# A change to a kernel

A Trainium2 kernel in raw Bass. Each change is traced through the code before it is run; then its result is given, and at the end why.

## The inputs

From the reference program:

~~~python
kernel_name = 'mk_lm_tower_d1_tok_ids768_r4_43e9fb'
~~~

The reference program's inputs, by name, type and shape:

~~~text
x: int32 [64, 128]
L0_tok_weight: float32 [50257, 192]
L0_attn_gate1: float32 []
L0_attn_in_proj_w: float32 [1030, 192]
L0_attn_conv_w: float32 [640, 4]
L0_attn_conv_b: float32 [640]
L0_attn_dt_bias: float32 [6]
L0_attn_A_log: float32 [6]
L0_attn_D: float32 [6]
L0_attn_norm_w: float32 [384]
L0_attn_out_proj_w: float32 [192, 384]
L0_ffn_Wsc: float32 [192, 4]
L0_ffn_bsc: float32 [4]
L0_ffn_W1c: float32 [4, 192, 768]
L0_ffn_b1c: float32 [4, 768]
L0_ffn_W2c: float32 [4, 768, 192]
L0_ffn_b2c: float32 [4, 192]
L0_ffn_Wsu: float32 [192, 4]
L0_ffn_bsu: float32 [4]
L0_ffn_W1u: float32 [4, 192, 768]
L0_ffn_b1u: float32 [4, 768]
L0_ffn_W2u: float32 [4, 768, 192]
L0_ffn_b2u: float32 [4, 192]
~~~

## The kernel

This version passes the check below. Parts that the changes do not touch are left out, as marked.

~~~python
from contextlib import ExitStack
import concourse.bass as bass
from concourse import mybir
F32 = mybir.dt.float32
I32 = mybir.dt.int32
BF16 = mybir.dt.bfloat16
ALU = mybir.AluOpType
ACT = mybir.ActivationFunctionType
AX = mybir.AxisListType
ds = bass.ds
P = 128
SEQS, L = 64, 128
NT = SEQS * L
D = 192
DB = D - P
GS = 4
NG = SEQS // GS
GL = GS * L
INNER, STATE, TAPS, HD = 384, 128, 4, 64
HEADS = INNER // HD
XBC = INNER + 2 * STATE
XT, ZT = XBC // P, INNER // P
PROJ = 2 * INNER + 2 * STATE + HEADS
F = 768
FC = F // P
FH = F // 2
NE = 4
CAP = NT // NE
LIST = NT
NLIST = NE * LIST + P
DUMMY = NT
UT = 4
TL = UT * P
TT = (NT // TL + NE, (NT - CAP) // TL + NE)
TS = NT // TL
BITS = 28
SEARCH = BITS // UT
LISTING = SEARCH + 2
CREDIT = 1
MAGIC = 12582912.0
QMAX, QEPS, LNEPS = 127.0, 1e-8, 1e-5
NO_SLOT = 40000.0
STEPS = dict(quant=4, clip=4, tap=10, dt0=1, soft=12, ssd=4, h1=2, pick1=2, pick2=11, find=6)
def wait(eng, sem, value):
    if not (isinstance(value, int) and value <= 0):
        eng.wait_ge(sem, value)
def wait_apart(eng, sem, value, marks):
    if not (isinstance(value, int) and value <= 0):
        eng.wait_ge(sem, value)
        if not isinstance(value, int):
            eng.sem_inc(marks, 1)
class Chain:
    def __init__(self, eng, sem, turn, steps):
        self.eng, self.sem, self.base, self.steps, self.n = eng, sem, turn * steps, steps, 0
    def __call__(self, ins, marks=None):
        self.n += 1
        ins.then_inc(self.sem, 1)
        if marks is None:
            self.eng.wait_ge(self.sem, self.base + self.n)
        else:
            wait_apart(self.eng, self.sem, self.base + self.n, marks)
    def end(self):
        assert self.n == self.steps, (self.n, self.steps)
def stages(i, u):
    it = 4 * i + u
    return [it - k if not isinstance(it, int) or 0 <= it - k < NG else None for k in range(5)]
def earlier(i, u, k):
    return 2 * i + (u - k) // 2
def pipeline(eng, body):
    for u in range(4):
        body(0, u)
    with eng.Fori(1, NG // 4) as i:
        for u in range(4):
            body(i, u)
    for u in range(4):
        body(NG // 4, u)
def build(nc, A, out):
    with ExitStack() as ctx:
        def sb(name, shape, dt=F32, c=ctx):
            return c.enter_context(nc.sbuf_tensor(name, shape, dt))
        def sem(name):
            return ctx.enter_context(nc.semaphore(name))
        def bank(name):
            return ctx.enter_context(nc.psum_tensor(name, [P, 512], F32))
        hr_dram = nc.dram_tensor("hr_dram", [NT + P, 2 * D], F32, kind="Internal").ap()
        list_c = nc.dram_tensor("list_c", [NLIST, 1], I32, kind="Internal").ap()
        list_u = nc.dram_tensor("list_u", [NLIST, 1], I32, kind="Internal").ap()
# ... lines 88 to 91 left out
        lt = sb("lt", [P, P])
        gt = sb("gt", [P, P])
        neghalf = sb("neghalf", [P, GS])
        fill = sb("fill", [P, NLIST // P], I32)
        zrow = sb("zrow", [P, 2 * D])
        tok = sb("tok", [P, SEQS], I32)
        xids = sb("xids", [P, SEQS + GS], I32)
        w4 = sb("w4", [P, NE])
        conf = sb("conf", [P, SEQS])
        ohc = sb("ohc", [P, SEQS, NE])
        ohu = sb("ohu", [P, SEQS, NE])
        acc = sb("acc", [P, GS + 1, NE])
        w1a = sb("w1a", [P, NE * F])
        w1b = sb("w1b", [P, NE * FH])
        w2s = sb("w2s", [P, NE * FC * D])
        b1s, b2s = sb("b1s", [P, NE * FC]), sb("b2s", [P, NE * D])
        turn_of = [sb(f"turn_of{m}", [1, 2, TT[m] + 1], I32) for m in range(2)]
        turns_n = [sb(f"turns_n{m}", [1, 1], I32) for m in range(2)]
        lst = sb("lst", [1, 4, NE])
        trow = sb("trow", [1, 4, TT[0] + 1])
        slot_u = sb("slot_u", [P, SEQS], I32)
        iota = sb("iota", [1, TT[0] + 1])
        base_e = sb("base_e", [1, NE])
        a = ctx.enter_context(ExitStack())
        win_a, win_b = sb("win_a", [P, PROJ], c=a), sb("win_b", [DB, PROJ], c=a)
        cw, cb = sb("cw", [P, XT, TAPS], c=a), sb("cb", [P, XT], c=a)
        wo = sb("wo", [P, ZT, D], c=a)
        nw, dskip = sb("nw", [P, ZT], c=a), sb("dskip", [P, ZT], c=a)
        dtb, nega = sb("dtb", [P, HEADS], c=a), sb("nega", [P, HEADS], c=a)
        gate = sb("gate", [P, 1], c=a)
        wr_a, wr_b, rb = sb("wr_a", [P, 2 * NE], c=a), sb("wr_b", [DB, 2 * NE], c=a), sb("rb", [P, 2 * NE], c=a)
        gidx = sb("gidx", [P, 2, GS], I32, c=a)
        gath = sb("gath", [P, 2, GS, D], c=a)
        h0 = sb("h0", [P, GS, D], c=a)
        xn = sb("xn", [P, GS, D], c=a)
        hx = sb("hx", [P, 4, GS, D], c=a)
        q1 = sb("q1", [P, 3, GS], c=a)
        st1, mv1 = sb("st1", [P, GS, 6], c=a), sb("mv1", [P, GS, 2], c=a)
        ve1, rstd1 = sb("ve1", [P, 2, GS], c=a), sb("rstd1", [P, 2, GS], c=a)
        xt_a, xt_b = sb("xt_a", [P, 2, GL], c=a), sb("xt_b", [DB, 2, GL], c=a)
        xbc = sb("xbc", [P, 2, XT, GL], c=a)
        zs = sb("zs", [P, 2, ZT, GL], c=a)
        dtr, dab, dtu = (sb(n, [P, 2, GS, HEADS], c=a) for n in ("dtr", "dab", "dtu"))
        dts, dta = sb("dts", [P, 2, GS, HEADS], c=a), sb("dta", [P, 2, GS, HEADS], c=a)
        sp1, sp2, sp3 = (sb(n, [P, GS, HEADS], c=a) for n in ("sp1", "sp2", "sp3"))
        seg_l = sb("seg_l", [P, 2, HEADS, P], c=a)
        dec = sb("dec", [P, 2, HEADS, P], c=a)
        mix = sb("mix", [P, 2, HEADS, P], c=a)
        cbm = sb("cbm", [P, P], c=a)
        xd = sb("xd", [P, 2, INNER], c=a)
        ybuf = sb("ybuf", [P, 2, ZT, GL], c=a)
        ysq = sb("ysq", [P, ZT, GL], c=a)
        ms, rs = sb("ms", [P, GS], c=a), sb("rs", [P, GS], c=a)
        hr = sb("hr", [P, 2, GS, 2 * D], c=a)
        st2, mv2 = sb("st2", [P, GS, 6], c=a), sb("mv2", [P, GS, 2], c=a)
        ve2, rstd2, nm2 = (sb(n, [P, GS], c=a) for n in ("ve2", "rstd2", "nm2"))
        x2t_a, x2t_b = sb("x2t_a", [P, GL], c=a), sb("x2t_b", [DB, GL], c=a)
        lg, dl, el, pk = (sb(n, [P, GS, 2, NE], c=a) for n in ("lg", "dl", "el", "pk"))
        oh = sb("oh", [P, GS, 2, NE], c=a)
        m8, e8, s8 = (sb(n, [P, GS, 2], c=a) for n in ("m8", "e8", "s8"))
        dst = sb("dst", [P, GS, NE], c=a)
        dest = sb("dest", [P, GS], c=a)
        desti, toki = sb("desti", [P, 2, GS], I32, c=a), sb("toki", [P, 2, GS], I32, c=a)
        a.close()
# ... lines 156 to 172 left out
        NC = NE * SEQS + NE
        cnt_a, cnt_b, ones_b, lt_b = (sb(n, [P, w], BF16) for n, w in (("cnt_a", NC), ("cnt_b", NC), ("ones_b", P), ("lt_b", P)))
        ht = sb("ht", [P, 2, F])
        osb = sb("osb", [P, UT, D])
        tp, mm0, mm1, sg0, sg1, cx, yb, misc = (bank(n) for n in ("tp", "mm0", "mm1", "sg0", "sg1", "cx", "yb", "misc"))
        mm = [mm0, mm1]
        hid, outp = ((mm0, mm1), (sg0, sg1)), (cx, yb)
        DTC, SQC, RTC, PFC, OUTC = 0, 32, 64, 96, 128
# ... lines 181 to 184 left out
        s_ve, s_rstd, s_xn, s_hx = sem("var1"), sem("rstd1_s"), sem("xn_s"), sem("hx_s")
        s_tr1, s_xt = sem("transposed1"), sem("xt_s")
        s_mm, s_ci, s_cv, s_xbc, s_z = sem("projected"), sem("conv_started"), sem("conv_done"), sem("xbc_s"), sem("z_s")
        s_zc = sem("z_copied")
        s_nm2, s_nr2 = sem("mean_times_rstd"), sem("shift2_s")
        s_dtp, s_dab, s_u, s_dt = sem("dt_projected"), sem("dt_abs"), sem("dt_exp"), sem("dt_s")
        s_sl, s_sg, s_e, s_cx, s_xd, s_m, s_yp, s_yd, s_y2 = (sem(n) for n in (
            "seg_left", "seg_sums", "decays", "cb_and_x", "xd_s", "mixed", "y_product", "y_read", "y_gated"))
        s_sq, s_sqa, s_ssq, s_ms, s_rs, s_o, s_h1, s_ve2, s_rstd2, s_xn2 = (sem(n) for n in (
            "y_squared", "y_squares_added", "y_sums", "mean_square", "rms", "out_product", "h1_s", "var2", "rstd2_s", "xn2_s"))
        s_tr2, s_x2t, s_rt, s_d, s_el, s_oh, s_pf, s_dest = (sem(n) for n in (
            "transposed2", "x2t_s", "routers", "logits", "router_exp", "one_hot", "prefixes", "dest_s"))
        s_st = [sem(f"stored{p}") for p in range(2)]
        s_sc = [sem(f"listed{p}") for p in range(2)]
        c_pool, c_sqa = sem("pool_chain"), sem("chain_squares")
        ch = {n: sem(f"chain_{n}") for n in STEPS}
        s_cmp, s_cnt, s_tab, s_slot = sem("compared"), sem("counted"), sem("tiles_listed"), sem("slots_found")
        s_s4 = sem("slot_copied")
        s_scd = sem("listed")
        s_su = [sem(f"listed_u{p}") for p in range(2)]
        s_dts, s_free = sem("dt_values"), sem("stage_a_done")
        marks_dve, marks_pe, marks_pool, marks_act, marks_sp = (
            sem(f"marks_{n}") for n in ("dve", "pe", "pool", "act", "sp"))
        c_setup, c_find = sem("chain_setup"), sem("chain_lists")
        block = ctx.enter_context(nc.Block())
        hr_by_seq = hr_dram[0:NT, :].rearrange("(b l) c -> l b c", l=L)
        n_wa = 16 * 16
        n_w = 16 * (2 + 4 * NE)
        def of_both(name):
            return [sem(f"{name}{m}") for m in range(2)]
        f_w, f_c, f_t, f_x, f_m1, f_ge, f_m2, f_r, f_o = (of_both(n) for n in (
            "turn_weights", "tile_ids_copied",
            "tile_transposed", "tile_x", "tile_hidden_product", "tile_gelu", "tile_out_product", "tile_rest", "tile_out"))
        f_id, f_g, f_s = ([[sem(f"{n}{m}_{u}") for u in range(UT)] for m in range(2)]
                          for n in ("tile_ids", "tile_gathered", "tile_scattered"))
        s_first = sem("first_mixture_done")
        def turn(i, body):
            for u in range(UT):
                body(i, u, i * UT + u)
        def turns(eng, m, body, start=1):
            n = 2 + eng.value_load(turns_n[m][0:1, 0:1], min_val=0, max_val=TT[m] - 2)
            with eng.Fori(start, TT[m]) as i:
                with eng.If(i < n):
                    turn(i, body)
            return n
        def load_biases(eng, to, names, done):
            for dst_, name in zip(to, names):
                eng.dma_start(dst_[:, :], A[name]).then_inc(done, 16)
        def load_expert(eng, e, to, names, done):
            w1a_, w1b_, w2_ = to
            w1, w2 = (A[n] for n in names)
            eng.dma_start(w1a_[:, ds(e * F, F)], w1[ds(e, 1), 0:P, :].rearrange("e p f -> p (e f)")).then_inc(done, 16)
            for n in range(2):
                eng.dma_start(w1b_[n * DB:(n + 1) * DB, ds(e * FH, FH)],
                              w1[ds(e, 1), P:D, n * FH:(n + 1) * FH].rearrange("e p f -> p (e f)")).then_inc(done, 16)
            eng.dma_start(w2_[:, ds(e * FC * D, FC * D)].rearrange("p (c n) -> p c n", c=FC),
                          w2[ds(e, 1), :, :].rearrange("e (c p) n -> p (e c) n", p=P)).then_inc(done, 16)
        def experts_sp(sp, m):
            sp.wait_ge(s_tab, m + 1)
            if m == 0:
                sp.wait_ge(s_fill, 48)
                for p in range(2):
                    sp.wait_ge(s_sc[p], 64 * (NG // 2))
            else:
                for p in range(2):
                    sp.wait_ge(s_su[p], 64 * (NG // 2))
                sp.wait_ge(s_first, 1)
            lists = (list_c, list_u)[m]
            def body(i, u, t):
                row = sp.value_load(turn_of[m][0:1, 0, ds(i, 1)], min_val=0, max_val=NLIST - TL)
                wait_apart(sp, f_c[m], UT * (i - 1) + u + 1, marks_sp)
                wait_apart(sp, f_g[m][u], 16 * (m + 1) * i, marks_sp)
                sp.dma_start(ids[:, u, :], lists[ds(row + u * P, P), :]).then_inc(f_id[m][u], 16)
            turn(0, body)
            turns(sp, m, body)
        @block.sync
        def _(sp):
            sp.dma_start(xids[:, 0:SEQS], A["x_t"]).then_inc(s_ids, 16)
            for dst_, src in (
                (win_a[:, :], A["w_in"][0:P, :]), (win_b[:, :], A["w_in"][P:D, :]),
                (cw[:, :, :], A["conv_w"].rearrange("(m p) k -> p m k", p=P)),
                (cb[:, :], A["conv_b"]),
                (dtb[:, :], A["dt_bias"]), (nega[:, :], A["a_log"]), (dskip[:, :], A["d_skip"]),
                (nw[:, :], A["norm_w"]), (gate[:, :], A["gate"]),
                (wo[:, :, :], A["w_out"].rearrange("(m p) n -> p m n", p=P)),
                (wr_a[:, :], A["w_route"][0:P, :]), (wr_b[:, :], A["w_route"][P:D, :]), (rb[:, :], A["b_route"]),
                (w4[:, :], A["w4"]), (iota[:, :], A["iota"]), (base_e[:, :], A["base_e"]),
            ):
                sp.dma_start(dst_, src).then_inc(s_wa, 16)
            sp.wait_ge(s_const, 1)
            for lst_ in (list_c, list_u):
                sp.dma_start(lst_.rearrange("(p n) o -> p (n o)", p=P), fill[:, :]).then_inc(s_fill, 16)
            sp.dma_start(hr_dram[NT:NT + P, :], zrow[:, :]).then_inc(s_fill, 16)
            sp.wait_ge(s_xn, 1)
            load_biases(sp, (b1s, b2s), ("b1c", "b2c"), s_wc)
            for e in range(NE):
                load_expert(sp, e, (w1a, w1b, w2s), ("w1c", "w2c"), s_wc)
            def body(i, u):
                g = stages(i, u)[3]
                if g is not None:
                    sp.wait_ge(s_xn2, g + 1)
                    sp.dma_start(hr_by_seq[:, ds(GS * g, GS), :], hr[:, (u + 1) % 2, :, :]).then_inc(s_st[(u + 1) % 2], 16)
            pipeline(sp, body)
            experts_sp(sp, 0)
            experts_sp(sp, 1)
        @block.gpsimd
        def _(pool):
            chain = [0]
            def link(ins):
                chain[0] += 1
                ins.then_inc(c_pool, 1)
                pool.wait_ge(c_pool, chain[0])
# ... lines 297 to 315 left out
            def gather(g, u):
                p = u % 2
                wait_apart(pool, s_ve, g - 1, marks_pool)
                nc.gpsimd.tensor_copy(gidx[:, p, :], xids[:, ds(GS * g, GS)]).then_inc(s_idx, 1)
                wait_apart(pool, s_idx, g + 1, marks_pool)
                for j in range(GS):
                    nc.gpsimd.indirect_dma_start(
                        out=gath[:, p, j, :], out_offset=None, in_=A["table"][:, :],
                        in_offset=bass.IndirectOffsetOnAxis(ap=gidx[:, p, j:j + 1], axis=0)).then_inc(s_gath[p], 16)
            def body(i, u):
                g1, g2, g3, g4, g5 = stages(i, u)
                def seg_left(g, p, j):
                    wait_apart(pool, s_dt, g + 1, marks_pool)
                    wait_apart(pool, s_sg, GS * g + j - 1, marks_pool)
                    nc.gpsimd.tensor_tensor(seg_l[:, j % 2, :, :], le[:, :].unsqueeze(1).broadcast_to([P, HEADS, P]),
                                            dta[:, p, j, :].unsqueeze(2).broadcast_to([P, HEADS, P]),
                                            ALU.mult).then_inc(s_sl, 1)
                def gate_y(j):
                    if g3 is None:
                        return
                    p, js = u % 2, slice(j * L, (j + 1) * L)
                    if j == 0:
                        wait_apart(pool, s_z, g3 + 1, marks_pool)
                        wait_apart(pool, s_zc, ZT * (g3 + 1), marks_pool)
                    wait_apart(pool, s_yd, GS * g3 + j + 1, marks_pool)
                    nc.gpsimd.tensor_tensor(ybuf[:, p, :, js], ybuf[:, p, :, js], zs[:, p, :, js], ALU.mult).then_inc(s_y2, 1)
                if g4 is not None:
                    wait_apart(pool, s_sq, g4 + 1, marks_pool)
# ... lines 344 to 397 left out
            pipeline(pool, body)
            def list_dropped(i, p, half):
                g = 2 * i + p
                if half == 0:
                    wait_apart(pool, s_su[p], 64 * i, marks_pool)
                    nc.gpsimd.tensor_copy(slot4[:, p, :], slot_u[:, ds(GS * g, GS)])
                    nc.gpsimd.tensor_copy(tok4[:, p, :], tok[:, ds(GS * g, GS)]).then_inc(s_s4, 1)
                    wait_apart(pool, s_s4, g + 1, marks_pool)
                for j in range(GS // 2 * half, GS // 2 * (half + 1)):
                    nc.gpsimd.indirect_dma_start(
                        out=list_u[:, :], out_offset=bass.IndirectOffsetOnAxis(ap=slot4[:, p, j:j + 1], axis=0),
                        in_=tok4[:, p, j:j + 1], in_offset=None,
                        bounds_check=NE * LIST - 1, oob_is_err=False).then_inc(s_su[p], 16)
            def experts(m):
                def gather_tile(i, u, t):
                    wait_apart(pool, f_id[m][u], 16 * (i + 1), marks_pool)
                    wait_apart(pool, f_r[m], t - UT + 1, marks_pool)
                    wait_apart(pool, f_t[m], t - UT + 1, marks_pool)
                    nc.gpsimd.indirect_dma_start(
                        out=xg[:, u, :], out_offset=None, in_=hr_dram[:, :],
                        in_offset=bass.IndirectOffsetOnAxis(ap=ids[:, u, :], axis=0)).then_inc(f_g[m][u], 16)
                    if m == 1:
                        nc.gpsimd.indirect_dma_start(
                            out=og[:, u, :], out_offset=None, in_=out_rows,
                            in_offset=bass.IndirectOffsetOnAxis(ap=ids[:, u, :], axis=0),
                            bounds_check=NT - 1, oob_is_err=False).then_inc(f_g[m][u], 16)
                def scatter_tile(u, t):
                    wait_apart(pool, f_o[m], t + 1, marks_pool)
                    wait_apart(pool, f_c[m], t + 1, marks_pool)
                    nc.gpsimd.indirect_dma_start(
                        out=out_rows, out_offset=bass.IndirectOffsetOnAxis(ap=ids_s[:, u, :], axis=0),
                        in_=osb[:, u, :], in_offset=None, bounds_check=NT - 1, oob_is_err=False).then_inc(f_s[m][u], 16)
                def keep_numbers(u, t, i):
                    wait_apart(pool, f_s[m][u], 16 * i, marks_pool)
                    nc.gpsimd.tensor_copy(ids_s[:, u, :], ids[:, u, :]).then_inc(f_c[m], 1)
                def body(i, u, t, between=None):
                    if not (isinstance(t, int) and t < 1):
                        keep_numbers((u - 1) % UT, t - 1, i if u else i - 1)
                    gather_tile(i, u, t)
                    if between is not None:
                        between()
                    if not (isinstance(t, int) and t < UT):
                        scatter_tile(u, t - UT)
                def listing_turn(i):
                    for u in range(UT):
                        body(i, u, i * UT + u, lambda: list_dropped(i - LISTING, u // 2, u % 2))
                turn(0, body)
                turn(1, body)
                if m == 0:
# ... lines 447 to 453 left out
                    for g in range(TS - LISTING, NG // 2):
                        for k in range(4):
                            list_dropped(g, k // 2, k % 2)
                else:
                    n = turns(pool, m, body, 2)
                keep_numbers(UT - 1, UT * n - 1, n - 1)
# ... lines 460 to 470 left out
        def _(act):
            act.wait_ge(s_wa, n_wa)
            nc.scalar.activation(nega[:, :], nega[:, :], ACT.Exp).then_inc(s_pe_, 1)
            nc.scalar.activation(gate[:, :], gate[:, :], ACT.Exp, scale=-1.0).then_inc(s_sig, 1)
            def body(i, u):
                g1, g2, g3, g4, g5 = stages(i, u)
                def decays(j):
                    if g3 is None:
                        return
                    act.wait_ge(s_sg, GS * g3 + j + 1)
                    wait(act, s_m, GS * g3 + j - 1)
                    nc.scalar.activation(dec[:, j % 2, 0:3, :], sg0[:, 0:3 * P].rearrange("p (h s) -> p h s", h=3), ACT.Exp)
                    nc.scalar.activation(dec[:, j % 2, 3:6, :], sg1[:, 0:3 * P].rearrange("p (h s) -> p h s", h=3),
                                         ACT.Exp).then_inc(s_e, 1)
                def start(m):
# ... lines 486 to 488 left out
                    if m == 0:
                        wait(act, s_y2, GS * (g2 - 1))
                    act.wait_ge(s_mm, (XT + ZT) * g2 + m + 1)
                    if m < XT:
                        nc.scalar.activation(xbc[:, p, m, :], mm[m % 2][:, :], ACT.Identity, bias=cb[:, m:m + 1],
                                             scale=cw[:, m, TAPS - 1:TAPS]).then_inc(s_ci, 1)
                    elif m == XT:
                        nc.scalar.copy(zs[:, p, m - XT, :], mm[m % 2][:, :]).then_inc(s_zc, 1)
                    else:
                        nc.scalar.activation(zs[:, p, m - XT, :], mm[m % 2][:, :], ACT.Silu).then_inc(s_zc, 1)
                def silus():
                    if g2 is None:
                        return
                    p = (u + 1) % 2
                    act.wait_ge(s_cv, XT * (g2 + 1))
                    nc.scalar.activation(xbc[:, p, :, :], xbc[:, p, :, :], ACT.Silu).then_inc(s_xbc, 1)
                    act.wait_ge(s_zc, ZT * g2 + 1)
                    nc.scalar.activation(zs[:, p, 0, :], zs[:, p, 0, :], ACT.Silu).then_inc(s_z, 1)
                def from_tp(g, k, half):
                    rows = (P, DB)[half]
                    if g is None:
                        return
                    if k == 2:
                        act.wait_ge(s_tr2, 2 * g + half + 1)
                        wait(act, s_rt, CREDIT + g)
                        nc.scalar.copy((x2t_a, x2t_b)[half][:, :], tp[0:rows, :]).then_inc(s_x2t, 1)
                    else:
                        act.wait_ge(s_tr1, 2 * g + half + 1)
                        wait(act, s_mm, (XT + ZT) * (g - 1))
                        nc.scalar.copy((xt_a, xt_b)[half][:, u % 2, :], tp[0:rows, :]).then_inc(s_xt, 1)
                decays(0)
                if g2 is not None:
                    act.wait_ge(s_dab, g2 + 1)
                    nc.scalar.activation(dtu[:, (u + 1) % 2, :, :], dab[:, (u + 1) % 2, :, :], ACT.Exp,
                                         scale=-1.0).then_inc(s_u, 1)
                start(0)
                from_tp(g5, 2, 0)
                from_tp(g5, 2, 1)
                if g4 is not None:
                    act.wait_ge(s_y2, GS * (g4 + 1))
                    wait(act, s_ssq, g4)
                    nc.scalar.activation(ysq[:, :, :], ybuf[:, (u + 1) % 2, :, :], ACT.Square).then_inc(s_sq, 1)
                start(1)
                decays(1)
                start(2)
                start(3)
                decays(2)
                start(4)
                if g5 is not None:
                    act.wait_ge(s_d, CREDIT + g5 + 1)
                    wait(act, s_oh, CREDIT + g5)
                    nc.scalar.activation(el[:, :, :, :], dl[:, :, :, :], ACT.Exp).then_inc(s_el, 1)
                start(5)
                decays(3)
# ... lines 543 to 555 left out
            def experts(m):
                b1_ = (b1s, b1s_u)[m]
                def copy_x(T, u):
                    act.wait_ge(f_t[m], T + 1)
                    wait(act, f_m1[m], T - 1)
                    nc.scalar.copy(fx_a[:, u % 2, :], tp[:, 0:P])
                    for n in range(2):
                        last = nc.scalar.copy(fx_b[n * DB:(n + 1) * DB, u % 2, :], tp[0:DB, P:2 * P])
                    last.then_inc(f_x[m], 1)
                def gelus(T, u, e):
                    wait(act, f_m2[m], T - 1)
                    wait_apart(act, f_m1[m], T + 1, marks_act)
                    for k in range(FC):
                        c = k % 3
                        last = nc.scalar.activation(ht[:, u % 2, k * P:(k + 1) * P], hid[u % 2][k // 3][:, c * P:(c + 1) * P],
                                                    ACT.Gelu, bias=b1_[:, ds(e * FC + k, 1)])
                    last.then_inc(f_ge[m], 1)
                def body(i, u, t):
                    if not (isinstance(t, int) and t == 0):
                        e = act.value_load(turn_of[m][0:1, 1, ds(i if u else i - 1, 1)], min_val=0, max_val=NE - 1)
                    copy_x(t, u)
                    if not (isinstance(t, int) and t == 0):
                        gelus(t - 1, (u - 1) % UT, e)
                turn(0, body)
                if m == 0:
                    load_biases(act, (b1s_u, b2s_u), ("b1u", "b2u"), s_wu)
                    with act.Fori(1, NE + 1) as i:
                        turn(i, body)
                        load_expert(act, i - 1, (w1a_u, w1b_u, w2s_u), ("w1u", "w2u"), s_wu)
                n = turns(act, m, body, NE + 1 if m == 0 else 1)
                e = act.value_load(turn_of[m][0:1, 1, ds(n - 1, 1)], min_val=0, max_val=NE - 1)
                gelus(UT * n - 1, UT - 1, e)
            act.wait_ge(s_free, 1)
# ... lines 589 to 596 left out
        def _(pe):
            mmul = nc.tensor.matmul
            pe.wait_ge(s_const, 1)
            pe.wait_ge(s_wa, n_wa)
            pe.wait_ge(s_prep, 1)
            def body(i, u):
                g1, g2, g3, g4, g5 = stages(i, u)
                def cap(v):
                    return min(v, NG) if isinstance(v, int) else v
                def seg(j):
                    if g3 is None:
                        return
                    pe.wait_ge(s_sl, GS * g3 + j + 1)
                    wait(pe, s_e, GS * g3 + j)
                    for b, bank_ in enumerate((sg0, sg1)):
                        last = mmul(bank_[:, 0:3 * P], gt[:, :], seg_l[:, j % 2, 3 * b:3 * b + 3, :], start=True, stop=True)
                    last.then_inc(s_sg, 1)
                def cbx(j):
                    if g3 is None:
                        return
                    p, js = u % 2, slice(j * L, (j + 1) * L)
                    pe.wait_ge(s_xbc, g3 + 1)
                    wait(pe, s_xd, GS * g3 + j)
                    mmul(cx[:, 0:P], xbc[:, p, ZT, js], xbc[:, p, ZT + 1, js], start=True, stop=True)
                    for c in range(ZT):
                        last = nc.tensor.transpose(cx[:, (c + 1) * P:(c + 2) * P], xbc[:, p, c, js], ident[:, :])
                    last.then_inc(s_cx, 1)
                def y(j):
                    if g3 is None:
                        return
                    pe.wait_ge(s_m, GS * g3 + j + 1)
                    wait(pe, s_yd, GS * g3 + j)
                    for h in range(HEADS):
                        r = (h % 2) * HD
                        last = mmul(yb[r:r + HD, (h // 2) * P:(h // 2 + 1) * P], xd[:, j % 2, h * HD:(h + 1) * HD],
                                    mix[:, j % 2, h, :], start=True, stop=True)
                    last.then_inc(s_yp, 1)
                def dt():
                    if g2 is None:
                        return
                    p = (u + 1) % 2
                    pe.wait_ge(s_xt, 2 * (g2 + 1))
                    wait(pe, s_dab, g2)
                    wait(pe, s_h1, 2 * (g2 - 2))
                    if not (isinstance(g2, int) and g2 < 4):
                        pe.wait_ge(s_dest, CREDIT + g2 - 3)
                    for j in range(GS):
                        o = misc[:, DTC + j * HEADS:DTC + (j + 1) * HEADS]
                        js = slice(j * L, (j + 1) * L)
                        mmul(o, xt_a[:, p, js], win_a[:, PROJ - HEADS:PROJ], start=True, stop=False)
                        last = mmul(o, xt_b[:, p, js], win_b[:, PROJ - HEADS:PROJ], start=False, stop=True)
                    last.then_inc(s_dtp, 1)
                def project(m):
                    if g2 is None:
                        return
                    p = (u + 1) % 2
                    if m < 2:
                        wait(pe, s_zc, ZT * (g2 - 1) + m + 2)
                    elif m - 2 < XT:
                        pe.wait_ge(s_cv, XT * g2 + m - 1)
                    else:
                        pe.wait_ge(s_zc, ZT * g2 + m - 1 - XT)
                    c0 = INNER + m * P if m < XT else (m - XT) * P
                    mmul(mm[m % 2][:, :], win_a[:, c0:c0 + P], xt_a[:, p, :], start=True, stop=False)
                    mmul(mm[m % 2][:, :], win_b[:, c0:c0 + P], xt_b[:, p, :], start=False, stop=True).then_inc(s_mm, 1)
                def sums():
                    if g4 is None:
                        return
                    pe.wait_ge(s_sqa, g4 + 1)
                    wait(pe, s_ms, g4)
                    wait(pe, s_dab, cap(g4 + 2))
                    wait(pe, s_h1, 2 * g4)
                    if not (isinstance(g4, int) and g4 == 0):
                        pe.wait_ge(s_dest, CREDIT + g4 - 1)
                    for j in range(GS):
                        last = mmul(misc[:, SQC + j:SQC + j + 1], ysq[:, 0, j * L:(j + 1) * L], ones[:, 0:1],
                                    start=True, stop=True)
                    last.then_inc(s_ssq, 1)
                def out_product(q):
                    if g4 is None:
                        return
                    wait(pe, s_h1, 2 * g4 + q)
                    if q == 0:
                        pe.wait_ge(s_ms, g4 + 1)
                        wait(pe, s_d, CREDIT + g4)
                    for j in range(2):
                        for c in range(ZT):
                            last = mmul(misc[:, OUTC + j * D:OUTC + (j + 1) * D],
                                        ybuf[:, (u + 1) % 2, c, (2 * q + j) * L:(2 * q + j + 1) * L],
                                        wo[:, c, :], start=(c == 0), stop=(c == ZT - 1))
                    last.then_inc(s_o, 1)
                def to_tp(g, k, half):
                    if g is None:
                        return
                    rows, c0 = (P, DB)[half], half * P
                    if half == 0:
                        pe.wait_ge((s_xn, s_xn2)[k - 1], g + 1)
                        if k == 2:
                            wait(pe, s_x2t, CREDIT + 2 * g)
                            wait(pe, s_xt, 2 * (min(g + 4, NG) if isinstance(g, int) else g + 4))
                        else:
                            wait(pe, s_xt, 2 * g)
                            wait(pe, s_x2t, CREDIT + 2 * (g - 3))
                    else:
                        wait_apart(pe, (s_xt, s_x2t)[k - 1], (0, CREDIT)[k - 1] + 2 * g + 1, marks_pe)
                    for j in range(GS):
                        src = xn[:, j, c0:c0 + rows] if k == 1 else hr[:, u % 2, j, D + c0:D + c0 + rows]
                        last = nc.tensor.transpose(tp[0:rows, j * L:(j + 1) * L], src, ident[:, :])
                    last.then_inc((s_tr1, s_tr2)[k - 1], 1)
                def routers():
                    if g5 is None:
                        return
                    pe.wait_ge(s_x2t, CREDIT + 2 * g5 + 2)
                    wait(pe, s_d, CREDIT + g5)
                    wait(pe, s_dab, cap(g5 + 3))
                    wait(pe, s_ms, cap(g5 + 2))
                    wait(pe, s_h1, 2 * cap(g5 + 1))
                    wait(pe, s_dest, CREDIT + g5)
                    for j in range(GS):
                        o = misc[:, RTC + j * 2 * NE:RTC + (j + 1) * 2 * NE]
                        mmul(o, x2t_a[:, j * L:(j + 1) * L], wr_a[:, :], start=True, stop=False)
                        last = mmul(o, x2t_b[:, j * L:(j + 1) * L], wr_b[:, :], start=False, stop=True)
                    last.then_inc(s_rt, 1)
                def prefixes():
                    if g5 is None:
                        return
                    pe.wait_ge(s_oh, CREDIT + g5 + 1)
                    wait(pe, s_dest, CREDIT + g5)
                    wait(pe, s_h1, 2 * cap(g5 + 2))
                    mmul(misc[:, PFC:PFC + GS * NE], lt[:, :], oh[:, :, 0, :], start=True, stop=False)
                    mmul(misc[:, PFC:PFC + GS * NE], ones[:, :], acc[:, 0:GS, :], start=False, stop=True).then_inc(s_pf, 1)
                seg(0)
                dt()
                project(0)
                to_tp(g5, 2, 0)
                cbx(0)
                to_tp(g5, 2, 1)
                project(1)
                seg(1)
                y(0)
                sums()
                project(2)
                cbx(1)
                routers()
                project(3)
                seg(2)
                y(1)
                project(4)
                cbx(2)
                out_product(0)
                project(5)
                seg(3)
                y(2)
                project(6)
                out_product(1)
                cbx(3)
                to_tp(g1, 1, 0)
                project(7)
                to_tp(g1, 1, 1)
                prefixes()
                y(3)
            pipeline(pe, body)
            pe.wait_ge(s_cmp, 1)
            mmul(yb[:, 0:NE], ones[:, :], acc[:, 0, :], start=True, stop=True).then_inc(s_cnt, 1)
            def experts(m):
                w2_ = (w2s, w2s_u)[m]
                def transpose_x(i, u, T):
                    pe.wait_ge(f_g[m][u], 16 * (m + 1) * (i + 1))
                    wait(pe, f_x[m], T)
                    nc.tensor.transpose(tp[:, 0:P], xg[:, u, D:D + P], ident[:, :])
                    nc.tensor.transpose(tp[0:DB, P:2 * P], xg[:, u, D + P:2 * D], ident[:, :]).then_inc(f_t[m], 1)
                def hidden_product(i, u, T):
                    if u == 0:
# ... lines 770 to 772 left out
                    for c in range(3):
                        for n in range(2):
                            mmul(hid[u % 2][n][:, c * P:(c + 1) * P], w1a_t[:, (3 * n + c) * P:(3 * n + c + 1) * P],
                                 fx_a[:, u % 2, :], start=True, stop=False)
                        for n in range(2):
                            r = slice(n * DB, (n + 1) * DB)
                            last = mmul(hid[u % 2][n][:, c * P:(c + 1) * P], w1b_t[r, c * P:(c + 1) * P],
                                        fx_b[r, u % 2, :], start=False, stop=True)
                    last.then_inc(f_m1[m], 1)
                def out_product(i, u, T):
                    e = pe.value_load(turn_of[m][0:1, 1, ds(i, 1)], min_val=0, max_val=NE - 1)
                    pe.wait_ge(f_ge[m], T + 1)
                    wait(pe, f_o[m], T - 1)
                    for k in range(FC):
                        last = mmul(outp[u % 2][:, 0:D], ht[:, u % 2, k * P:(k + 1) * P],
                                    w2_[:, ds(e * (FC * D) + k * D, D)], start=(k == 0), stop=(k == FC - 1))
                    last.then_inc(f_m2[m], 1)
                    if m == 0:
                        count(T)
                def count(T):
                    pe.wait_ge(s_cmp, T + 2)
                    mmul(misc[:, 0:NC], ones_b[:, :], cnt_a[:, :], start=True, stop=False)
                    mmul(misc[:, 0:NC], lt_b[:, :], cnt_b[:, :], start=False, stop=True).then_inc(s_cnt, 1)
                def body(i, u, t):
                    transpose_x(i, u, t)
                    if not (isinstance(t, int) and t < 1):
                        hidden_product(i if u else i - 1, (u - 1) % UT, t - 1)
                    if not (isinstance(t, int) and t < 2):
                        out_product(i if u > 1 else i - 1, (u - 2) % UT, t - 2)
                turn(0, body)
                n = turns(pe, m, body)
# ... lines 804 to 814 left out
        def _(dve):
# ... lines 816 to 818 left out
            def link(ins):
                n_setup[0] += 1
                ins.then_inc(c_setup, 1)
                dve.wait_ge(c_setup, n_setup[0])
# ... lines 823 to 830 left out
            def norm_stats(x, st, mv, ve, link):
                for j in range(GS):
                    last = v.bn_stats(st[:, j, :], x(j))
                link(last, marks_dve)
                for j in range(GS):
                    last = v.bn_aggr(mv[:, j, :], st[:, j, :])
                link(last)
                return ts(ve, mv[:, :, 1], LNEPS, None, ALU.add)
            def quantise(g, u, turn_):
                p, link = u % 2, Chain(dve, ch["quant"], g, STEPS["quant"])
                dve.wait_ge(s_gath[p], 64 * (turn_ + 1))
                link(v.tensor_reduce(q1[:, 0, :], gath[:, p, :, :], AX.X, ALU.max, apply_absolute_value=True))
                link(ts(q1[:, 1, :], q1[:, 0, :], 1.0 / QMAX, QEPS, ALU.mult, ALU.max))
                link(v.reciprocal(q1[:, 2, :], q1[:, 1, :]))
                wait(dve, s_hx, g)
                for j in range(GS):
                    last = ts(h0[:, j, :], gath[:, p, j, :], q1[:, 2, j:j + 1], MAGIC, ALU.mult, ALU.add)
                link(last)
                link.end()
            quantise(0, 0, 0)
            def body(i, u):
                g1, g2, g3, g4, g5 = stages(i, u)
                chains = {n: Chain(dve, ch[n], g, STEPS[n]) for n, g in (
                    ("clip", g1), ("dt0", g2), ("tap", g2), ("soft", g2), ("ssd", g3), ("h1", g4),
                    ("pick1", g5), ("pick2", g5)) if g is not None}
                r8 = lambda t_: t_[:, :, :, :].rearrange("p j r e -> p (j r) e")
                b8 = lambda t_: t_[:, :, :].rearrange("p j r -> p (j r)").unsqueeze(2).broadcast_to([P, GS * 2, NE])
                def clip():
# ... lines 859 to 864 left out
                    link(last)
                    norm_stats(lambda j: h0[:, j, :], st1, mv1, ve1[:, p, :], link).then_inc(s_ve, 1)
                    link.end()
                    if isinstance(g1, int) and g1 == 0:
# ... lines 869 to 873 left out
                def steps_abs():
                    if g2 is None:
                        return
                    p, link = (u + 1) % 2, chains["dt0"]
                    dve.wait_ge(s_dtp, g2 + 1)
                    link(tt(dtr[:, p, :, :], misc[:, DTC:DTC + GS * HEADS].rearrange("p (j h) -> p j h", j=GS),
                            dtb[:, :].unsqueeze(1).broadcast_to([P, GS, HEADS]), ALU.add))
                    link.end()
                    x_ = dtr[:, p, :, :].rearrange("p j h -> p (j h)")
                    stt(out=dab[:, p, :, :].rearrange("p j h -> p (j h)"), in0=x_, scalar=-1.0, in1=x_,
                        op0=ALU.mult, op1=ALU.max).then_inc(s_dab, 1)
                def steps_softplus():
# ... lines 886 to 889 left out
                    U, DTR, DTS = flat(dtu[:, p, :, :]), flat(dtr[:, p, :, :]), flat(dts[:, p, :, :])
# ... lines 891 to 907 left out
                def conv(m):
                    if g2 is None:
                        return
                    p, link = (u + 1) % 2, chains["tap"]
                    dve.wait_ge(s_ci, XT * g2 + m + 1)
                    src = mm[m % 2][:, :].rearrange("p (j t) -> p j t", j=GS)
                    dst_ = xbc[:, p, m, :].rearrange("p (j t) -> p j t", j=GS)
# ... lines 915 to 921 left out
                def weights(j):
# ... lines 923 to 929 left out
                    tt(xd[:, j % 2, :].rearrange("p (h n) -> p h n", h=HEADS),
                       cx[:, P:4 * P].rearrange("p (h n) -> p h n", h=HEADS),
                       dts[:, p, j, :].unsqueeze(2).broadcast_to([P, HEADS, HD]), ALU.mult).then_inc(s_xd, 1)
                    dve.wait_ge(s_e, GS * g3 + j + 1)
                    tt(mix[:, j % 2, :, :], dec[:, j % 2, :, :], cbm[:, :].unsqueeze(1).broadcast_to([P, HEADS, P]),
                       ALU.mult).then_inc(s_m, 1)
                def y(j):
                    if g3 is None:
                        return
                    p, js = u % 2, slice(j * L, (j + 1) * L)
                    if j == 0:
                        wait(dve, s_o, 2 * (g3 - 1))
                    dve.wait_ge(s_yp, GS * g3 + j + 1)
                    for c in range(ZT):
                        last = stt(out=ybuf[:, p, c, js], in0=xbc[:, p, c, js], scalar=dskip[:, c:c + 1],
                                   in1=yb[:, c * P:(c + 1) * P], op0=ALU.mult, op1=ALU.add)
                    last.then_inc(s_yd, 1)
                def mean_square():
                    if g4 is None:
                        return
                    dve.wait_ge(s_ssq, g4 + 1)
                    ts(ms[:, :], misc[:, SQC:SQC + GS], 1.0 / INNER, LNEPS, ALU.mult, ALU.add).then_inc(s_ms, 1)
                def residual(q):
                    if g4 is None:
# ... lines 954 to 965 left out
                def stats2():
                    if g4 is None:
                        return
                    dve.wait_ge(s_h1, 2 * g4 + 2)
                    norm_stats(lambda j: hr[:, (u + 1) % 2, j, 0:D], st2, mv2, ve2[:, :], chains["h1"]).then_inc(s_ve2, 1)
                    chains["h1"].end()
                def logits():
                    if g5 is None:
                        return
                    link = chains["pick1"]
                    dve.wait_ge(s_rt, CREDIT + g5 + 1)
                    wait(dve, s_el, CREDIT + g5)
                    link(tt(lg[:, :, :, :].rearrange("p j r e -> p j (r e)"),
                            misc[:, RTC:RTC + GS * 2 * NE].rearrange("p (j n) -> p j n", j=GS),
                            rb[:, :].unsqueeze(1).broadcast_to([P, GS, 2 * NE]), ALU.add))
                    link(v.tensor_reduce(m8[:, :, :], lg[:, :, :, :], AX.X, ALU.max))
                    tt(r8(dl), r8(lg), b8(m8), ALU.subtract).then_inc(s_d, 1)
                    link.end()
# ... lines 984 to 1004 left out
                def places():
# ... lines 1006 to 1015 left out
                    v.tensor_copy(desti[:, p, :], dest[:, :])
                    v.tensor_copy(toki[:, p, :], tok[:, ds(GS * g5, GS)]).then_inc(s_dest, 1)
                steps_abs()
                conv(0)
# ... lines 1020 to 1047 left out
            def link(ins):
                nf[0] += 1
                ins.then_inc(c_find, 1)
                dve.wait_ge(c_find, nf[0])
# ... lines 1052 to 1082 left out
            def turn_weights(m, i):
                w1a_, w1b_ = ((w1a, w1b), (w1a_u, w1b_u))[m]
                e = dve.value_load(turn_of[m][0:1, 1, ds(i, 1)], min_val=0, max_val=NE - 1)
                wait(dve, f_m1[m], UT * i)
                v.tensor_copy(w1a_t[:, :], w1a_[:, ds(e * F, F)])
                v.tensor_copy(w1b_t[:, :], w1b_[:, ds(e * FH, FH)]).then_inc(f_w[m], 1)
            dve.wait_ge(s_tab, 1)
            dve.wait_ge(s_wc, n_w)
# ... lines 1091 to 1108 left out
            def search(t):
                link = Chain(dve, ch["find"], t, STEPS["find"])
                dve.wait_ge(s_cnt, t + 2)
                link(v.tensor_reduce(tot[:, :], counts, AX.X, ALU.add))
                link(ts(tot[:, :], tot[:, :], float(CAP), None, ALU.is_ge))
                link(tt(tot[:, :], tot[:, :], step[:, :], ALU.mult))
                link(tt(thr[:, :], thr[:, :], tot[:, :], ALU.add))
                link(ts(step[:, :], step[:, :], 0.5, None, ALU.mult))
                link(tt(cand[:, :], thr[:, :], step[:, :], ALU.add))
                link.end()
                tt(cnt(cnt_a), key[:, :, :], eb(cand), ALU.is_ge).then_inc(s_cmp, 1)
            def above():
                dve.wait_ge(s_cnt, BITS + 2)
                tt(cmp_[:, :, :], key[:, :, :], eb(thr), ALU.is_gt)
                link(tt(eqk[:, :, :], key[:, :, :], eb(thr), ALU.is_equal))
                v.tensor_copy(cnt(cnt_a), cmp_[:, :, :]).then_inc(s_cmp, 1)
            def at_threshold():
                dve.wait_ge(s_cnt, BITS + 3)
                link(v.tensor_reduce(tot[:, :], counts, AX.X, ALU.add))
                link(ts(need[:, :], tot[:, :], -1.0, float(CAP), ALU.mult, ALU.add))
                for e in range(NE):
                    last = v.tensor_tensor_scan(out=scn[:, e, :], data0=eqk[:, e, :], data1=zero[:, :], initial=0.0,
                                                op0=ALU.add, op1=ALU.add)
                link(last)
                v.tensor_copy(cnt(cnt_b), eqk[:, :, :])
                tt(cnt(cnt_a), scn[:, :, :], eqk[:, :, :], ALU.subtract).then_inc(s_cmp, 1)
# ... lines 1135 to 1150 left out
            def slots():
                dve.wait_ge(s_cnt, BITS + 5)
                link(tt(tmp[:, :, :], counts, cmp_[:, :, :], ALU.mult))
                link(v.tensor_reduce(slotf[:, :], tmp[:, :, :].rearrange("p e b -> p b e"), AX.X, ALU.add))
                link(ts(drop[:, :], drop[:, :], -NO_SLOT, NO_SLOT, ALU.mult, ALU.add))
                link(tt(slotf[:, :], slotf[:, :], drop[:, :], ALU.add))
                v.tensor_copy(slot_u[:, :], slotf[:, :]).then_inc(s_slot, 1)
                turn_table(1, misc[0:1, NE * SEQS:NC])
                dve.sem_inc(s_cmp, 1)
            def experts(m):
                b2_ = (b2s, b2s_u)[m]
                def body(i, u, t):
                    rest = xg[:, u, 0:D] if m == 0 else og[:, u, :]
                    e = dve.value_load(turn_of[m][0:1, 1, ds(i, 1)], min_val=0, max_val=NE - 1)
                    dve.wait_ge(f_g[m][u], 16 * (m + 1) * (i + 1))
                    wait(dve, f_s[m][u], 16 * i)
                    tt(osb[:, u, :], rest, b2_[:, ds(e * D, D)], ALU.add).then_inc(f_r[m], 1)
                    if u == 2:
                        turn_weights(m, i + 1)
                    dve.wait_ge(f_r[m], t + 1)
                    dve.wait_ge(f_m2[m], t + 1)
                    tt(osb[:, u, :], outp[u % 2][:, 0:D], osb[:, u, :], ALU.add).then_inc(f_o[m], 1)
                def searching(i, u, t):
                    body(i, u, t)
                    search(t)
                def ranking(i, u, t):
                    body(i, u, t)
                    (above, at_threshold, dropped, slots)[u]()
                def passing(i, u, t):
                    body(i, u, t)
                    dve.sem_inc(s_cmp, 1)
# ... lines 1182 to 1197 left out
_INS = ["x_t", "table", "w_in", "conv_w", "conv_b", "dt_bias", "a_log", "d_skip", "norm_w", "gate", "w_out",
        "w_route", "b_route", "w4", "iota", "base_e", "w1c", "w2c", "b1c", "b2c", "w1u", "w2u", "b1u", "b2u"]
def kernel(x, L0_tok_weight, L0_attn_gate1, L0_attn_in_proj_w, L0_attn_conv_w, L0_attn_conv_b, L0_attn_dt_bias,
# ... lines 1201 to 1204 left out
    from concourse.bass_utils import run_bass_kernel_spmd as run
    def rows(v):
        return np.broadcast_to(np.asarray(v).reshape(1, -1), (P, np.asarray(v).size))
    def by_part(b):
        return np.asarray(b).reshape(NE * FC, P).T
# ... lines 1210 to 1224 left out
    for name in _INS:
        arrays[f"in_{name}_dram"] = np.ascontiguousarray(a[name])
        args[name] = nc.dram_tensor(f"in_{name}_dram", arrays[f"in_{name}_dram"].shape,
                                    mybir.dt.from_np(arrays[f"in_{name}_dram"].dtype), kind="ExternalInput").ap()
    out = nc.dram_tensor("out_0_dram", (SEQS, L, D), F32, kind="ExternalOutput").ap()
# ... lines 1230 to 1233 left out
~~~

## The check

Each version is built for the chip and then run in the instruction-level simulator with its race detector on. The run must end, and the outputs must be finite and agree with the reference within bounds. A version can fail by a data race, a semaphore race, a deadlock, NaN or inf, wrong values, a read of memory that it has not written, or a refusal by the build. The simulator fills memory that was never written with NaN and refuses most reads of bytes that still belong to an earlier tile. The race detector takes semaphore waits and drains, with what follows from them, as order. Queue order serves between TensorE's matmuls and transposes, except in the row-tile case below; on another engine it does not order a compute instruction's write after an earlier compute instruction's read, whatever the distance. It also counts as data races, when nothing orders them, two engines on one PSUM bank and 32-partition quadrant, reads included; two matmuls from different row tiles of one tiling mode into one bank and quadrant; and two Pool instructions in which different Q7 cores both read or both write the same 16 partitions, the cores being counted from each operand's start partition. A wait on an engine's compute instruction covers its earlier compute instructions. Most reads of SBUF or PSUM bytes last written under another tensor's name are refused, padding included.

## Change 1, to the kernel above

~~~diff
--- before.py
+++ after.py
@@ -113,7 +113,7 @@
         iota = sb("iota", [1, TT[0] + 1])
         base_e = sb("base_e", [1, NE])
         a = ctx.enter_context(ExitStack())
-        win_a, win_b = sb("win_a", [P, PROJ], c=a), sb("win_b", [DB, PROJ], c=a)
+        win_a, win_b = sb("win_a", [P, PROJ], c=a), sb("win_b", [P, PROJ], c=a)
         cw, cb = sb("cw", [P, XT, TAPS], c=a), sb("cb", [P, XT], c=a)
         wo = sb("wo", [P, ZT, D], c=a)
         nw, dskip = sb("nw", [P, ZT], c=a), sb("dskip", [P, ZT], c=a)
@@ -128,7 +128,7 @@
         q1 = sb("q1", [P, 3, GS], c=a)
         st1, mv1 = sb("st1", [P, GS, 6], c=a), sb("mv1", [P, GS, 2], c=a)
         ve1, rstd1 = sb("ve1", [P, 2, GS], c=a), sb("rstd1", [P, 2, GS], c=a)
-        xt_a, xt_b = sb("xt_a", [P, 2, GL], c=a), sb("xt_b", [DB, 2, GL], c=a)
+        xt_a, xt_b = sb("xt_a", [P, 2, GL], c=a), sb("xt_b", [P, 2, GL], c=a)
         xbc = sb("xbc", [P, 2, XT, GL], c=a)
         zs = sb("zs", [P, 2, ZT, GL], c=a)
         dtr, dab, dtu = (sb(n, [P, 2, GS, HEADS], c=a) for n in ("dtr", "dab", "dtu"))
@@ -208,7 +208,7 @@
         c_setup, c_find = sem("chain_setup"), sem("chain_lists")
         block = ctx.enter_context(nc.Block())
         hr_by_seq = hr_dram[0:NT, :].rearrange("(b l) c -> l b c", l=L)
-        n_wa = 16 * 16
+        n_wa = 16 * 17
         n_w = 16 * (2 + 4 * NE)
         def of_both(name):
             return [sem(f"{name}{m}") for m in range(2)]
@@ -261,7 +261,7 @@
         def _(sp):
             sp.dma_start(xids[:, 0:SEQS], A["x_t"]).then_inc(s_ids, 16)
             for dst_, src in (
-                (win_a[:, :], A["w_in"][0:P, :]), (win_b[:, :], A["w_in"][P:D, :]),
+                (win_a[:, :], A["w_in"][0:P, :]), (win_b[0:DB, :], A["w_in"][P:D, :]), (win_b[DB:P, :], A["w_in"][P:D, :]),
                 (cw[:, :, :], A["conv_w"].rearrange("(m p) k -> p m k", p=P)),
                 (cb[:, :], A["conv_b"]),
                 (dtb[:, :], A["dt_bias"]), (nega[:, :], A["a_log"]), (dskip[:, :], A["d_skip"]),
@@ -515,7 +515,9 @@
                     else:
                         act.wait_ge(s_tr1, 2 * g + half + 1)
                         wait(act, s_mm, (XT + ZT) * (g - 1))
-                        nc.scalar.copy((xt_a, xt_b)[half][:, u % 2, :], tp[0:rows, :]).then_inc(s_xt, 1)
+                        for r in ((0,), (0, DB))[half]:
+                            last = nc.scalar.copy((xt_a, xt_b)[half][r:r + rows, u % 2, :], tp[0:rows, :])
+                        last.then_inc(s_xt, 1)
                 decays(0)
                 if g2 is not None:
                     act.wait_ge(s_dab, g2 + 1)
@@ -644,7 +646,7 @@
                         o = misc[:, DTC + j * HEADS:DTC + (j + 1) * HEADS]
                         js = slice(j * L, (j + 1) * L)
                         mmul(o, xt_a[:, p, js], win_a[:, PROJ - HEADS:PROJ], start=True, stop=False)
-                        last = mmul(o, xt_b[:, p, js], win_b[:, PROJ - HEADS:PROJ], start=False, stop=True)
+                        last = mmul(o, xt_b[0:DB, p, js], win_b[0:DB, PROJ - HEADS:PROJ], start=False, stop=True)
                     last.then_inc(s_dtp, 1)
                 def project(m):
                     if g2 is None:
@@ -656,9 +658,12 @@
                         pe.wait_ge(s_cv, XT * g2 + m - 1)
                     else:
                         pe.wait_ge(s_zc, ZT * g2 + m - 1 - XT)
-                    c0 = INNER + m * P if m < XT else (m - XT) * P
-                    mmul(mm[m % 2][:, :], win_a[:, c0:c0 + P], xt_a[:, p, :], start=True, stop=False)
-                    mmul(mm[m % 2][:, :], win_b[:, c0:c0 + P], xt_b[:, p, :], start=False, stop=True).then_inc(s_mm, 1)
+                    column = lambda k: INNER + k * P if k < XT else (k - XT) * P
+                    mmul(mm[m % 2][:, :], win_a[:, ds(column(m), P)], xt_a[:, p, :], start=True, stop=False)
+                    if m % 2 == 1:
+                        for k in (m - 1, m):
+                            r = slice(k % 2 * DB, k % 2 * DB + DB)
+                            mmul(mm[k % 2][:, :], win_b[r, ds(column(k), P)], xt_b[r, p, :], start=False, stop=True).then_inc(s_mm, 1)
                 def sums():
                     if g4 is None:
                         return
@@ -730,8 +735,8 @@
                 project(0)
                 to_tp(g5, 2, 0)
                 cbx(0)
+                project(1)
                 to_tp(g5, 2, 1)
-                project(1)
                 seg(1)
                 y(0)
                 sums()
~~~

### Trace

1. The hunks in order.
- `win_b` goes from [DB, PROJ] to [P, PROJ].
- `xt_b` goes from [DB, 2, GL] to [P, 2, GL].
- `n_wa` goes from 16·16 to 16·17, on `s_wa`.
- The sync queue loads `win_b[0:DB]` and `win_b[DB:P]` from the same rows of `w_in`.
- `from_tp` with k = 1 copies half 1 twice, to partitions 0 and 64 of `xt_b`. Only the last copy increments `s_xt`.
- `dt` names rows 0:DB of both operands.
- `project(m)` issues the K=128 matmul for every m. The K=64 matmuls of a pair come in the odd call, from rows 0:64 into `mm[0]` and from rows 64:128 into `mm[1]`.
- In the PE body, `project(1)` moves ahead of `to_tp(g5, 2, 1)`.

2. Space and loads. Does `win_b` or `xt_b` grow? The allocator reserves a tile's bytes on all 128 partitions anyway, so bytes per partition are unchanged. The DMA list holds win_a, two win_b, cw, cb, dtb, nega, dskip, nw, gate, wo, wr_a, wr_b, rb, w4, iota and base_e. That is 17 entries and 272 increments. `pe.wait_ge(s_wa, n_wa)` needs exactly 272, so both halves of `win_b` have landed before the first matmul.

3. The two copies in `from_tp`. For half 1, rows = 64, and the destinations are `xt_b[0:64, u % 2, :]` and `xt_b[64:128, u % 2, :]`, both from `tp[0:64, :]`. Shapes are 64 × 512 on each side. The shift from partition 0 to 64 has the form of `copy_x`, where `fx_b[n * DB:(n + 1) * DB, ...]` is filled from `tp[0:DB, ...]`. Half 0 loops once with r = 0. Each call increments `s_xt` once, so the count stays at 2 per group. ScalarE is a strict FIFO, and under the check a wait on the last copy covers the first one. PE rewrites `tp` only after that `s_xt` value, so neither read is overtaken.

4. Reuse of the `xt_b` slots. Group g writes slot g % 2, last read by group g−2. `wait(act, s_mm, (XT + ZT) * (g - 1))` at g = 2 needs 8. The eighth increment is the K=64 matmul of m = 7, in group 0. The `dt` matmuls of group 0 and all its other projections precede it on PE. Both new copies follow this wait, so the old readers are finished.

5. Count and order on `s_mm`. The calls m = 0, 2, 4 and 6 give no increment. The calls m = 1, 3, 5 and 7 give two each, first for k = m−1 and then for k = m. Thus group g2 still adds 8, and value 8·g2 + k + 1 still means that output k is complete. All of `start`'s thresholds keep their meaning.

6. Columns. `column(0)` = 384 and `column(4)` = 896, whose slice ends at 1024. `column(5)` = 0 and `column(7)` = 256. These equal the old `c0`. At m = 5 the pair is k = 4 (column 896, `mm[0]`) and k = 5 (column 0, `mm[1]`). Each K=64 product lands in the bank that its own K=128 product opened.

7. Accumulation and row tiles. `mm[0]` now stays open from `project(2)` to `project(3)`, with `cbx(1)` and `routers()` between. Could their start=True matmuls clear its bits? The Trainium skill's PSUM page limits the clearing to the written bank and quadrants, and these write `cx` and `misc`. Between m = 0 and 1 come `tp` and `cx`; between 4 and 5, `cx` and `misc`; between 6 and 7, `misc`, `cx` and `tp`. None is `mm[0]`.
Do two 64-row tiles meet in one bank? Row 0 writes `mm[0]` and row 64 writes `mm[1]`, on every trip. The full-array opening followed by a row-64 closing into one bank is the form `hidden_product` uses with n = 1. Operands on both sides start at the same partition, 0 or 64.

8. Bank reuse. `project(2)` waits `s_cv` ≥ 5·g2 + 1, so conv(0) has left `mm[0]`. `project(3)` waits 5·g2 + 2, which frees `mm[1]`. `project(6)` takes the branch m − 2 = 4 < 5 and waits 5·g2 + 5, so conv(4) is finished. `project(7)` waits `s_zc` ≥ 3·g2 + 1, the copy of m = 5. Next group, `project(0)` waits for the second z copy (m = 6) and `project(1)` for the third (m = 7). The deferred matmul into `mm[0]` lies after its opening one, and `start(m-1)` cannot read before the deferred increment. No reader overlaps.

9. Does the start of a trip deadlock? ACT's `start(0)` needs 8·g2 + 1, now given in `project(1)`. With `to_tp(g5, 2, 1)` still ahead there would be a cycle: it waits on `s_x2t` from `from_tp(g5, 2, 0)`, which stands behind `start(0)`. The moved line removes it. Ahead of `project(1)` there remain `seg(0)`, `dt`, `project(0)`, `to_tp(g5, 2, 0)` and `cbx(0)`. Their waits (`s_sl`, `s_e`, `s_xt`, `s_xn2`, `s_xbc`, `s_xd` ≥ 4·g3) do not ask for this trip's `start(0)` as far as the printed lines go. `project(1)` itself needs only `s_zc` ≥ 3·g2, from the previous trip. Closed.

10. The pair (2, 3). `start(2)` now waits for PE to pass `cbx(1)` and `routers()`. `cbx(1)` needs `s_xd` ≥ 4·g3 + 1, from weights(0). `routers` needs both x2t copies, made before `start(1)`, and `s_ms` ≥ g5 + 2 = g4 + 1 of this trip, from `mean_square`. The sums feeding it need `Square`, which is ahead of `start(1)` on ACT. So a cycle would need DVE to stand at conv(2) before weights(0) or `mean_square`. DVE's call order after conv(0) is left out, so this is a residual risk, not a shown cycle. `project(3)` also needs conv(1), whose `start(1)` was released in `project(1)`.

11. The pair (4, 5). Before `project(5)` stand seg(2), y(1), `project(4)`, cbx(2) and `out_product(0)`. seg(2) needs decays(1), ahead of `start(2)`. y(1) and cbx(2) need weights(1), which needs decays(1). `project(4)` needs conv(2). `out_product(0)` needs `s_d` ≥ CREDIT + g5 + 1, the current logits. Logits wait for the current `s_rt` and only the previous `s_el`, so ACT's `Exp` behind `start(4)` is not in that path. A cycle would again come of conv(4) ahead of weights(1), y(0) or logits on DVE, whose order is not printed.

12. The pair (6, 7). y(2) and seg(3) need decays(2), ahead of `start(4)`. `project(7)` needs `start(5)`, released in `project(5)`. The z outputs feed no conv, so DVE does not stall on `start(6)`. `to_tp(g1, 1, 0)` needs `s_xn`, whose producer is left out. `to_tp(g1, 1, 1)`, which needs ACT's half-0 copy, already comes after `project(7)`. ACT may therefore have `start(6)` before or after that copy.

13. First and last trips. At g2 = None `project` returns before any matmul, both calls of a pair alike. At g2 = 0 `project(0)` and `project(1)` wait on nonpositive values and run. Pairs never straddle trips, so no group is left open, and the experts' use of `mm0` and `mm1` begins after whole pairs.

14. Weighing. Counts, operands, slots and banks close on printed lines. The riskiest new access is the row-64 matmul into `mm[1]` reading `xt_b[64:128]`; `pe.wait_ge(s_xt, 2 * (g2 + 1))` in `dt` closes it. The remaining doubt is a deadlock through DVE's unprinted order in steps 10 and 11. No printed line forms such a cycle, so the forecast is a pass.

Verdict before the run: it passes the check (chance of passing: 77 in 100).

### Result

The version passed the check. It also gave the right result on a Trainium2 chip.

## Why change 1 passed

A near version deadlocked:

~~~text
DeadlockException: Deadlock detected!
simulate(): machine quiescent with 7 timeline(s) still parked — deadlock:
  Core 0: ACT waits for PE, PE waits for ACT.
  The program has branches, so an instruction said to be still to come may never run.
  Core 0: ACT is stuck at I-2428 (Activation, kernel.py:493): projected (Sem118) is 24 and must be >= 25. PE I-4736 (Matmult, kernel.py:666) would add 1, but comes 7 instructions after I-4727, where PE is stuck; 39 more instructions would add to it.
[cut]
~~~

From that version to this one:

~~~diff
--- before.py
+++ after.py
@@ -736,6 +736,6 @@
                 to_tp(g5, 2, 0)
                 cbx(0)
+                project(1)
                 to_tp(g5, 2, 1)
-                project(1)
                 seg(1)
                 y(0)
~~~

Giving the K=64 half of a pair to the odd call moves the first `s_mm` increment of a trip from `project(0)` into `project(1)`. ACT's `start(0)` waits `(XT + ZT) * g2 + m + 1`, so it now needs `project(1)`. On ACT, `from_tp(g5, 2, 0)` stands behind `start(0)`. On PE, `to_tp(g5, 2, 1)` waits for the `s_x2t` increment of that same copy. The placing of `project(1)` before `to_tp(g5, 2, 1)` keeps the two queues from waiting on each other.

The near version has them the other way round. Its message fits: `projected` is 24 and must be at least 25, which is 8·3 + 0 + 1, so g2 = 3 and g5 = 0, the first trip in which both stages are live. PE is stuck 7 instructions before the matmul that would add 1. The message as printed does not name PE's wait. The two versions differ only in whether `project(1)` stands behind the one wait of `to_tp(0, 2, 1)`, for `s_x2t` at `CREDIT` + 1 = 2, so that wait is the one that holds PE.

The kernel before the change tolerated that order because `project(0)` itself incremented `s_mm`. The deciding rule, that each engine stops at its first unmet wait in queue order, comes from the code and the message. The rest holds by count: two increments in each odd call leave 8 per group, in the order of k.

The trace in hindsight. Step 9 decided it: it named the exact cycle that the near version meets and the moved line that removes it. One list there is short: "Their waits (`s_sl`, `s_e`, `s_xt`, `s_xn2`, `s_xbc`, `s_xd` ≥ 4·g3)" leaves out `s_dab`, `s_h1` and `s_dest` of `dt`, `s_zc` of `project(0)` and `s_x2t` of `to_tp(g5, 2, 0)`. For g2 and g5 these ask only for values of earlier trips, so the conclusion stands.

Steps 10, 11 and 12 rested on left-out lines: DVE's call order, the producer of `s_xn` and ACT's place for `start(6)`. The pass settles for the simulator that none of them closes a cycle, and the chip run gave the right result too.

To carry over. When matmuls are paired so that a semaphore increment moves to a later call, list every PE wait between the old and new place, and check that none needs an instruction queued behind the consumer of that increment.
